# A change to a kernel

A Trainium2 kernel in Tile for eight cores. Each change is traced through the code before it is run; then its result is given, and at the end why.

## The inputs

From the reference program:

~~~python
kernel_name = 'mk_xattn_ffn_d1_seqx_r4_4d04ca'
~~~

The reference program's inputs, by name, type and shape, before any split over the cores:

~~~text
x: bfloat16 [8, 512, 256]
ctx_1024: bfloat16 [8, 512, 256]
L0_xattn_wq_w: bfloat16 [256, 256]
L0_xattn_wq_b: bfloat16 [256]
L0_xattn_wk_w: bfloat16 [256, 256]
L0_xattn_wk_b: bfloat16 [256]
L0_xattn_wv_w: bfloat16 [256, 256]
L0_xattn_wv_b: bfloat16 [256]
L0_xattn_wo_w: bfloat16 [256, 256]
L0_xattn_wo_b: bfloat16 [256]
L0_ffn_router_w: bfloat16 [8, 256]
L0_ffn_w1: bfloat16 [8, 256, 1024]
L0_ffn_w2: bfloat16 [8, 1024, 256]
~~~

## The kernel

This version passes the check below.

~~~python
import concourse.tile as tile
import concourse.bass as bass
from concourse import libnrt, mybir
F32 = mybir.dt.float32
BF = mybir.dt.bfloat16
I32 = mybir.dt.int32
U32 = mybir.dt.uint32
I16 = mybir.dt.int16
AF = mybir.ActivationFunctionType
ALU = mybir.AluOpType
AX = mybir.AxisListType
PA = libnrt.PhysicalAddress
ALL8 = ("core_a", "core_b", "hbm")
def input_shard_spec():
    return {"x": (ALL8, None, None), "ctx_1024": (ALL8, None, None)}
def kernel(tc, ins, outs):
    nc = tc.nc
    out = outs[0]
    x_d = ins["x"]
    c_d = ins["ctx_1024"]
    with (
        tc.sbuf_pool(name="const", bufs=1) as cp,
        tc.sbuf_pool(name="work", bufs=1) as wp,
        tc.psum_pool(name="ps", bufs=1) as ps,
    ):
        E = mybir.EngineType
        x_sb = cp.tile([128, 4, 256], BF, name="x_sb")
        c_sb = cp.tile([128, 4, 256], BF, name="c_sb")
        wsb = {nm: cp.tile([128, 2, 256], BF, name=nm + "_sb") for nm in ("wk", "wq", "wv", "wo")}
        def load_x(eng, dst, src, i):
            eng.dma_start(out=dst[:, 2 * i:2 * i + 2, :],
                          in_=src[0, i * 256:(i + 1) * 256, :].rearrange("(p a) d -> p a d", p=128))
        def load_w(eng, nm):
            eng.dma_start(out=wsb[nm][:], in_=ins[f"L0_xattn_{nm}_w"].rearrange("(a p) d -> p a d", p=128))
        load_x(nc.sync, x_sb, x_d, 0)
        load_x(nc.scalar, c_sb, c_d, 0)
        load_w(nc.sync, "wk")
        load_x(nc.scalar, c_sb, c_d, 1)
        load_w(nc.sync, "wq")
        nc.scalar.preload_act_table_set("natural_log_exp_and_others")
        ones = cp.tile([128, 128], BF, name="ones")
        nc.vector.memset(ones[:], 1.0)
        zeros = cp.tile([128, 512], BF, name="zeros")
        nc.vector.memset(zeros[:], 0.0)
        ident = cp.tile([128, 128], BF, name="ident")
        nc.gpsimd.affine_select(out=ident[:], in_=ones[:], pattern=[[-1, 128]], compare_op=ALU.is_equal,
                                fill=0.0, base=0, channel_multiplier=1)
        brow = cp.tile([1, 2, 256], BF, name="brow")
        bvo = cp.tile([128, 2, 256], BF, name="bvo")
        for i, nm in ((1, "wk"), (0, "wq")):
            nc.gpsimd.dma_start(out=brow[:, i, :], in_=ins[f"L0_xattn_{nm}_b"][None, :])
        load_x(nc.sync, x_sb, x_d, 1)
        load_w(nc.sync, "wv")
        load_w(nc.sync, "wo")
        for i, nm in ((2, "wv"), (3, "wo")):
            nc.sync.dma_start(out=bvo[:, i - 2, :], in_=ins[f"L0_xattn_{nm}_b"][None, :].broadcast_to([128, 256]))
        r_sb = cp.tile([8, 256], BF, name="r_sb")
        nc.sync.dma_start(out=r_sb[:], in_=ins["L0_ffn_router_w"][:, :])
        w1_sb = cp.tile([128, 8, 2, 1024], BF, name="w1_sb")
        w2_sb = cp.tile([128, 8, 8, 256], BF, name="w2_sb")
        def load_experts():
            for e in range(8):
                nc.sync.dma_start(out=w1_sb[:, e], in_=ins["L0_ffn_w1"][e].rearrange("(c p) h -> p c h", p=128))
                nc.sync.dma_start(out=w2_sb[:, e], in_=ins["L0_ffn_w2"][e].rearrange("(m p) d -> p m d", p=128))
        hm0 = cp.tile([128, 8], F32, name="hm0")
        hmask = cp.tile([128, 8], F32, name="hmask")
        nc.gpsimd.affine_select(out=hm0[:], in_=ones[:, 0:8], pattern=[[-16, 8]], compare_op=ALU.is_ge,
                                fill=0.0, base=0, channel_multiplier=1)
        nc.gpsimd.affine_select(out=hmask[:], in_=hm0[:], pattern=[[16, 8]], compare_op=ALU.is_ge,
                                fill=0.0, base=15, channel_multiplier=-1)
        epst = cp.tile([128, 1], F32, name="epst")
        nc.vector.memset(epst[:], 1e-5)
        v_aug = cp.tile([128, 4, 16, 17], BF, name="v_aug")
        nc.gpsimd.memset(v_aug[:, :, :, 16:17], 1.0)
        mone = cp.tile([128, 2], F32, name="mone")
        nc.gpsimd.memset(mone[:], -1.0)
        euler = cp.tile([128, 8], F32, name="euler")
        nc.gpsimd.memset(euler[:], 2.718281828459045)
        gatew = cp.tile([128, 8], F32, name="gatew")
        nc.gpsimd.memset(gatew[:, 0:2], 1.0)
        nc.gpsimd.memset(gatew[:, 2:8], 1e-9)
        mhalf = cp.tile([128, 2], F32, name="mhalf")
        nc.gpsimd.memset(mhalf[:], -0.5)
        triu = cp.tile([128, 128], BF, name="triu")
        nc.gpsimd.affine_select(out=triu[:], in_=ones[:], pattern=[[1, 128]], compare_op=ALU.is_gt,
                                fill=0.0, base=0, channel_multiplier=-1)
        iota0 = cp.tile([128, 512], I16, name="iota0")
        nc.gpsimd.iota(iota0[:], [[1, 512]], base=0, channel_multiplier=0, allow_small_or_imprecise_dtypes=True)
        iota8 = cp.tile([128, 8], F32, name="iota8")
        nc.gpsimd.iota(iota8[:], [[1, 8]], base=0, channel_multiplier=0, allow_small_or_imprecise_dtypes=True)
        ys = [cp.tile([128, 2, 256], BF, name=f"ys{i}") for i in range(4)]
        xsall = [cp.tile([128, 2, 768], BF, name=f"xsall{i}") for i in range(2)]
        for i in range(4):
            nc.gpsimd.memset(ys[i][:], 0.0)
        for i in range(2):
            nc.gpsimd.memset(xsall[i][:, :, 512:768], 0.0)
        def bank(shape, dt, name):
            return ps.tile(shape, dt, name=name, tag="b", bufs=3)
        def big(shape, dt, name):
            return ps.tile(shape, dt, name=name, tag="sc", bufs=2)
        def ln_stats(src):
            st = wp.tile([128, 2, 6], F32, name="st", bufs=2)
            mv = wp.tile([128, 2, 2], F32, name="mv", bufs=2)
            for a in range(2):
                nc.vector.bn_stats(out=st[:, a, :], in_=src[a])
            for a in range(2):
                nc.vector.bn_aggr(out=mv[:, a, :], in_=st[:, a, :])
            return mv
        def ln_rstd(mv, on_act, rs=None):
            if rs is None:
                rs = wp.tile([128, 2], F32, name="rs0", bufs=2)
            if on_act:
                nc.scalar.activation(rs[:], mv[:, :, 1], AF.Ln, bias=epst[:])
                nc.scalar.activation(rs[:], rs[:], AF.Exp, scale=-0.5)
            else:
                nc.vector.tensor_scalar(out=rs[:], in0=mv[:, :, 1], scalar1=1e-5, scalar2=None, op0=ALU.add)
                nc.gpsimd.tensor_tensor(out=rs[:], in0=rs[:], in1=mhalf[:], op=ALU.pow)
            return rs
        def ln_apply(src, mv, rs):
            xn = wp.tile([128, 2, 256], BF, name="xn", bufs=3)
            for a in range(2):
                nc.vector.tensor_scalar(out=xn[:, a, :], in0=src[a], scalar1=mv[:, a, 0:1], scalar2=rs[:, a:a + 1],
                                        op0=ALU.subtract, op1=ALU.mult)
            return xn
        def transpose_pair(src):
            p = bank([128, 2, 256], BF, "tpp")
            transpose_into(p, src)
            return p
        def transpose_into(p, src):
            for a in range(2):
                for c in range(2):
                    nc.tensor.transpose(p[:, c, a * 128:(a + 1) * 128], src[:, a, c * 128:(c + 1) * 128], ident[:])
        wT = {}
        def transpose_weight(nm, on_act=False):
            p = transpose_pair(wsb[nm])
            wT[nm] = cp.tile([128, 2, 256], BF, name=nm + "T")
            if on_act:
                nc.scalar.copy(wT[nm][:], p[:])
            else:
                nc.vector.tensor_copy(wT[nm][:], p[:])
        cT = cp.tile([128, 2, 512], BF, name="cT")
        kT = cp.tile([128, 2, 512], BF, name="kT")
        kz = cp.tile([128, 16, 512], BF, name="kz")
        xnT = cp.tile([128, 2, 512], BF, name="xnT")
        qT = cp.tile([128, 2, 512], BF, name="qT")
        bcol = cp.tile([128, 4], F32, name="bcol")
        rT = cp.tile([128, 2, 8], BF, name="rT")
        res = cp.tile([128, 4, 256], BF, name="res")
        def make_c(i, on_act):
            p = transpose_pair(c_sb[:, 2 * i:2 * i + 2, :])
            if on_act:
                nc.scalar.copy(cT[:, :, i * 256:(i + 1) * 256], p[:])
            else:
                nc.vector.tensor_copy(cT[:, :, i * 256:(i + 1) * 256], p[:])
        def make_bcol():
            bcp = bank([128, 4], F32, "bcp")
            for i in range(2):
                for c in range(2):
                    nc.tensor.matmul(bcp[:, 2 * i + c:2 * i + c + 1], lhsT=brow[0:1, i, c * 128:(c + 1) * 128],
                                     rhs=ones[0:1, 0:1], start=True, stop=True)
            nc.vector.tensor_copy(bcol[:], bcp[:])
        def make_k(G, on_act):
            kp = bank([128, 512], F32, "kp")
            for c in range(2):
                nc.tensor.matmul(kp[:], lhsT=wT["wk"][:, c, G * 128:(G + 1) * 128], rhs=cT[:, c, :],
                                 start=c == 0, stop=c == 1)
            if on_act:
                nc.scalar.activation(kT[:, G, :], kp[:], AF.Identity, bias=bcol[:, 2 + G:3 + G])
            else:
                nc.vector.tensor_scalar(out=kT[:, G, :], in0=kp[:], scalar1=bcol[:, 2 + G:3 + G], scalar2=None,
                                        op0=ALU.add)
        def make_kz(h):
            nc.vector.tensor_scalar(out=kz[:, h, :], in0=kT[:, h // 8, :], scalar1=hmask[:, h % 8:h % 8 + 1],
                                    scalar2=None, op0=ALU.mult)
        def q_proj(hf, Gs, on_act=False):
            for G in Gs:
                qp = bank([128, 256], F32, "qp")
                for c in range(2):
                    nc.tensor.matmul(qp[:], lhsT=wT["wq"][:, c, G * 128:(G + 1) * 128],
                                     rhs=xnT[:, c, hf * 256:(hf + 1) * 256], start=c == 0, stop=c == 1)
                if on_act:
                    nc.scalar.activation(qT[:, G, hf * 256:(hf + 1) * 256], qp[:], AF.Identity, bias=bcol[:, G:G + 1])
                else:
                    nc.vector.tensor_scalar(out=qT[:, G, hf * 256:(hf + 1) * 256], in0=qp[:],
                                            scalar1=bcol[:, G:G + 1], scalar2=None, op0=ALU.add)
        def x_src(hf):
            return [x_sb[:, 2 * hf + a, :] for a in range(2)]
        def xn_transposed(hf, xn):
            p = transpose_pair(xn)
            nc.vector.tensor_copy(xnT[:, :, hf * 256:(hf + 1) * 256], p[:])
        def make_v(a2):
            vp = bank([128, 2, 256], F32, "vp")
            for a in range(2):
                s0 = (2 * a2 + a) * 128
                for c in range(2):
                    nc.tensor.matmul(vp[:, a, :], lhsT=cT[:, c, s0:s0 + 128], rhs=wT["wv"][:, c, :],
                                     start=c == 0, stop=c == 1)
            for a in range(2):
                nc.vector.tensor_tensor(out=v_aug[:, 2 * a2 + a, :, 0:16],
                                        in0=vp[:, a, :].rearrange("p (h d) -> p h d", h=16),
                                        in1=bvo[:, 0, :].rearrange("p (h d) -> p h d", h=16), op=ALU.add)
        def make_rT():
            rTp = bank([128, 2, 8], BF, "rTp")
            for c in range(2):
                nc.tensor.transpose(rTp[:, c, :], r_sb[:, c * 128:(c + 1) * 128], ident[0:8, 0:8])
            nc.vector.tensor_copy(rT[:], rTp[:])
        scs, pts, avs, ats, rds = {}, {}, {}, {}, {}
        def qk(u):
            hf, h = divmod(u, 16)
            sc = big([128, 4, 256], F32, "sc")
            for st in range(4):
                nc.tensor.matmul(sc[:, st, :], lhsT=kz[:, h, st * 128:(st + 1) * 128],
                                 rhs=qT[:, h // 8, hf * 256:(hf + 1) * 256], start=True, stop=True)
            scs[u] = sc
        def ex(u):
            pt = wp.tile([128, 4, 256], BF, name="pt", bufs=5)
            nc.scalar.activation(pt[:], scs.pop(u)[:], AF.Exp, scale=0.25)
            pts[u] = pt
        def av(u):
            hf, h = divmod(u, 16)
            G, j = divmod(h, 8)
            if j == 0:
                avs[hf, G] = ps.tile([128, 2, 8, 17], F32, name="av", bufs=1)
                if G == 0:
                    ats[hf] = wp.tile([128, 2, 256], BF, name="at", bufs=2)
                    rds[hf] = wp.tile([128, 2, 2, 8, 1], F32, name="rd", bufs=2)
            o = avs[hf, G]
            pt = pts.pop(u)
            for a in range(2):
                for st in range(4):
                    nc.tensor.matmul(o[:, a, j, :], lhsT=pt[:, st, a * 128:(a + 1) * 128],
                                     rhs=v_aug[:, st, h, :], start=st == 0, stop=st == 3)
            if j == 7:
                rd = rds[hf][:, G]
                nc.vector.reciprocal(rd, o[:, :, :, 16:17])
                nc.vector.tensor_tensor(
                    out=ats[hf][:, :, G * 128:(G + 1) * 128].rearrange("p a (h d) -> p a h d", h=8),
                    in0=o[:, :, :, 0:16], in1=rd.broadcast_to([128, 2, 8, 16]), op=ALU.mult)
        bad = {}
        def keep_warm(b, n):
            for _ in range(n):
                nc.tensor.matmul(b[:], lhsT=zeros[:, 0:128], rhs=zeros[:], start=True, stop=True)
        def check_rows(hf, r):
            rd = rds[hf][:].rearrange("p g a h o -> p (g a h o)")
            cl = wp.tile([128, 32], F32, name="cl", bufs=2)
            ok = wp.tile([128, 32], BF, name="ok", bufs=2)
            nc.vector.tensor_scalar(out=cl[:], in0=rd, scalar1=1e-30, scalar2=1e25, op0=ALU.max, op1=ALU.min)
            okc = wp.tile([128, 1], BF, name="okc", bufs=2)
            nc.vector.scalar_tensor_tensor(out=ok[:], in0=cl[:], scalar=1.0, in1=rd, op0=ALU.mult, op1=ALU.is_equal,
                                           accum_out=okc[:])
            yield
            cnt = bank([128, 512], F32, "cnt")
            keep_warm(cnt, 2 * hf)
            nc.tensor.matmul(cnt[:, 0:1], lhsT=ones[:], rhs=okc[:], start=True, stop=True)
            toti = wp.tile([1, 1], I32, name="toti", bufs=2)
            nc.vector.tensor_scalar(out=toti[:], in0=cnt[0:1, 0:1], scalar1=-1.0, scalar2=4096.0, op0=ALU.mult, op1=ALU.add)
            yield
            bad[hf] = nc.values_load(toti[0:1, 0:1], min_val=0, max_val=4096,
                                     skip_runtime_bounds_check_because="a count of 4096 zeros and ones")
            if hf:
                keep_warm(bank([128, 512], F32, "idle"), 2)
            yield
            with tc.If(bad[hf] != 0, label=f"guard{hf}"):
                one = ps.tile([128, 512], F32, name="av", bufs=1) if hf else bank([128, 512], F32, "one")
                safe_attention(hf, one)
                redo = project(hf, r, one)
                if hf:
                    step(redo)
                else:
                    drain(redo)
            yield
        def safe_attention(hf, sc):
            tp = sc[:].bitcast(BF)[:, 0:512].rearrange("p (s t) -> p s t", s=4)
            with tc.For_i(0, 8) as j:
                for G in range(2):
                    for a in range(2):
                        nc.tensor.matmul(sc[:], lhsT=qT[:, G, hf * 256 + a * 128:hf * 256 + (a + 1) * 128],
                                         rhs=kz[:, bass.ds(j + 8 * G, 1), :].rearrange("p o s -> p (o s)"),
                                         start=True, stop=True)
                        mx = wp.tile([128, 1], F32, name="gmx")
                        nc.vector.reduce_max(out=mx[:], in_=sc[:], axis=AX.X)
                        sh = wp.tile([128, 512], F32, name="gsh")
                        nc.vector.tensor_scalar(out=sh[:], in0=sc[:], scalar1=mx[:], scalar2=0.25,
                                                op0=ALU.subtract, op1=ALU.mult)
                        prt = wp.tile([128, 2, 512], BF, name="gpr")
                        pr = prt[:, 0, :]
                        nc.gpsimd.tensor_tensor(out=pr, in0=euler[:, 0:1].broadcast_to([128, 512]), in1=sh[:],
                                                op=ALU.pow)
                        for st in range(4):
                            nc.tensor.transpose(tp[:, st, :], pr[:, st * 128:(st + 1) * 128], ident[:])
                        pt = prt[:, 1, :].rearrange("p (s t) -> p s t", s=4)
                        nc.vector.tensor_copy(pt, tp)
                        for st in range(4):
                            nc.tensor.matmul(sc[:, 0:17], lhsT=pt[:, st, :],
                                             rhs=v_aug[:, st, bass.ds(j + 8 * G, 1), :].rearrange("p o d -> p (o d)"),
                                             start=st == 0, stop=st == 3)
                        rd = wp.tile([128, 1], F32, name="grd")
                        nc.vector.reciprocal(rd[:], sc[:, 16:17])
                        nc.vector.tensor_scalar(out=ats[hf][:, a, bass.ds(j * 16 + G * 128, 16)], in0=sc[:, 0:16],
                                                scalar1=rd[:], scalar2=None, op0=ALU.mult)
        def project(hf, r, one=None):
            if "x2" not in r:
                r.update(aT=wp.tile([128, 2, 256], BF, name="aT", bufs=2),
                         x2=wp.tile([128, 2, 256], F32, name="x2", bufs=2),
                         st=wp.tile([128, 2, 6], F32, name="st", bufs=2),
                         mv=wp.tile([128, 2, 2], F32, name="mv", bufs=2),
                         rs=wp.tile([128, 2], F32, name="rs", bufs=2))
            aT, x2, st, mv, rs = (r[k] for k in ("aT", "x2", "st", "mv", "rs"))
            for a in range(2 if one is None or hf == 0 else 0):
                nc.gpsimd.tensor_tensor(out=x2[:, a, :], in0=x_sb[:, 2 * hf + a, :], in1=bvo[:, 1, :], op=ALU.add)
            if one is None:
                p = transpose_pair(ats[hf])
                nc.vector.tensor_copy(aT[:], p[:])
            else:
                p = one[:].bitcast(BF)[:, 0:512].rearrange("p (c t) -> p c t", c=2)
                transpose_into(p, ats[hf])
                nc.vector.tensor_copy(aT[:], p)
            yield
            if one is None:
                op = [bank([128, 256], F32, "op")[:] for _ in range(2)]
            else:
                op = [one[:, a * 256:(a + 1) * 256] for a in range(2)]
            for a in range(2):
                for G in range(2):
                    nc.tensor.matmul(op[a], lhsT=aT[:, G, a * 128:(a + 1) * 128], rhs=wT["wo"][:, G, :],
                                     start=G == 0, stop=G == 1)
                nc.vector.tensor_tensor(out=x2[:, a, :], in0=op[a], in1=x2[:, a, :], op=ALU.add)
                if hf == 0 or a:
                    for b in range(a if hf == 0 else 0, 2 if a else 1):
                        nc.vector.bn_stats(out=st[:, b, :], in_=x2[:, b, :])
                if a:
                    for b in range(2):
                        nc.vector.bn_aggr(out=mv[:, b, :], in_=st[:, b, :])
                    ln_rstd(mv, False, rs)
                yield
        def chain(hf, r):
            yield from project(hf, r)
            mv, rs = r["mv"], r["rs"]
            src = [r["x2"][:, a, :] for a in range(2)]
            xn = ln_apply(src, mv, rs)
            yield
            p2 = transpose_pair(xn)
            xT = wp.tile([128, 2, 256], BF, name="xT", bufs=2)
            nc.vector.tensor_copy(xT[:], p2[:])
            yield
            lp = bank([128, 2, 8], F32, "lp")
            for a in range(2):
                for c in range(2):
                    nc.tensor.matmul(lp[:, a, :], lhsT=xT[:, c, a * 128:(a + 1) * 128], rhs=rT[:, c, :],
                                     start=c == 0, stop=c == 1)
            top = wp.tile([128, 2, 8], F32, name="top", bufs=2)
            idx = wp.tile([128, 2, 8, 1], U32, name="idx", bufs=2)
            for a in range(2):
                nc.vector.max(out=top[:, a, :], in_=lp[:, a, :])
            for a in range(2):
                nc.vector.max_index(out=idx[:, a, :, 0], in_max=top[:, a, :], in_values=lp[:, a, :])
            cmp = wp.tile([128, 2, 2, 2, 8], F32, name="cmp", bufs=2)
            for q, o in ((0, ALU.is_equal), (1, ALU.is_gt)):
                nc.vector.tensor_tensor(out=cmp[:, q], in0=iota8[:, None, None, :].broadcast_to([128, 2, 2, 8]),
                                        in1=idx[:, :, 0:2, :].broadcast_to([128, 2, 2, 8]), op=o)
            mk = wp.tile([128, 2, 2, 8], BF, name="mk", bufs=2)
            cv = cmp[:].rearrange("p q a k e -> p (q a) k e")
            nc.vector.tensor_tensor(out=mk[:].rearrange("p q a e -> p (q a) e"), in0=cv[:, :, 0, :], in1=cv[:, :, 1, :],
                                    op=ALU.add)
            dl = wp.tile([128, 2, 8], F32, name="dl", bufs=2)
            nc.vector.tensor_tensor(out=dl[:], in0=top[:], in1=top[:, :, 0:1].broadcast_to([128, 2, 8]), op=ALU.subtract)
            yield
            pp = bank([128, 4, 1, 8], F32, "pp")
            for i, terms in enumerate((
                ((triu, 0, 0), (ones, 1, 0), (ones, 1, 1)),
                ((ones, 0, 0), (triu, 0, 1), (ones, 1, 0), (ones, 1, 1)),
                ((ones, 0, 0), (ones, 0, 1)),
                ((ones, 1, 0), (ones, 1, 1)),
            )):
                for j, (w, q, a) in enumerate(terms):
                    nc.tensor.matmul(pp[:, i, 0, :], lhsT=w[:], rhs=mk[:, q, a, :], start=j == 0,
                                     stop=j == len(terms) - 1)
            gk = wp.tile([128, 2, 2, 8], F32, name="gk", bufs=2)
            nc.vector.tensor_tensor(out=gk[:], in0=cmp[:, 0], in1=pp[:, 0:2].broadcast_to([128, 2, 2, 8]), op=ALU.mult)
            ni = wp.tile([1, 8], I32, name="ni", bufs=2)
            nc.vector.tensor_scalar(out=ni[:], in0=pp[0:1, 2, 0, :], scalar1=1.0, scalar2=256.0, op0=ALU.max, op1=ALU.min)
            gp = wp.tile([128, 4], F32, name="gp", bufs=2)
            nc.vector.reduce_sum(out=gp[:], in_=gk[:].rearrange("p a k e -> p (a k) e"), axis=AX.X)
            ofi = wp.tile([1, 8], I32, name="ofi", bufs=2)
            nc.vector.tensor_scalar(out=ofi[:], in0=pp[0:1, 3, 0, :], scalar1=512.0, scalar2=None, op0=ALU.min)
            r.update(ni=ni, ofi=ofi, gp=gp, dl=dl)
            d0 = wp.tile([128, 2, 512], BF, name="d0", bufs=2)
            dis = wp.tile([128, 2, 512], BF, name="dis", bufs=2)
            r.update(d0=d0, dis=dis)
            for a in range(2):
                nc.vector.tensor_scalar(out=d0[:, a, :], in0=iota0[:], scalar1=gp[:, 2 * a:2 * a + 1], scalar2=None,
                                        op0=ALU.is_equal)
                nc.vector.tensor_scalar(out=dis[:, a, :], in0=iota0[:], scalar1=gp[:, 2 * a + 1:2 * a + 2],
                                        scalar2=None, op0=ALU.is_equal)
                nc.vector.tensor_tensor(out=dis[:, a, :], in0=dis[:, a, :], in1=d0[:, a, :], op=ALU.add)
                yield
            for c in range(2):
                xg = bank([128, 512], F32, "xg")
                for a in range(2):
                    nc.tensor.matmul(xg[:], lhsT=xn[:, a, c * 128:(c + 1) * 128], rhs=dis[:, a, :],
                                     start=a == 0, stop=a == 1)
                    if hf == 0 and a == 0:
                        yield
                if c and hf:
                    nc.scalar.copy(xsall[hf][:, c, 0:512], xg[:])
                else:
                    nc.vector.tensor_copy(xsall[hf][:, c, 0:512], xg[:])
                yield
        def combine_matrix(hf, r):
            P = nc.gpsimd
            dl = r["dl"]
            if hf == 0:
                es = r["es"]
            else:
                es = wp.tile([128, 2, 8], F32, name="es", bufs=2)
                th = wp.tile([128, 2, 8], F32, name="th")
                td = wp.tile([128, 2, 8], F32, name="td")
                nc.scalar.activation(th[:], dl[:], AF.Tanh, scale=0.5)
                nc.vector.tensor_scalar(out=td[:], in0=th[:], scalar1=-1.0, scalar2=1.0, op0=ALU.mult, op1=ALU.add)
                nc.vector.reciprocal(td[:], td[:])
                nc.vector.scalar_tensor_tensor(out=es[:], in0=th[:], scalar=1.0, in1=td[:], op0=ALU.add, op1=ALU.mult)
            ew = wp.tile([128, 2, 8], F32, name="ew", bufs=2)
            P.tensor_tensor(out=ew[:], in0=es[:], in1=gatew[:, None, :].broadcast_to([128, 2, 8]), op=ALU.mult)
            h = 4
            while h:
                P.tensor_tensor(out=ew[:, :, 0:h], in0=ew[:, :, 0:h], in1=ew[:, :, h:2 * h], op=ALU.add)
                h //= 2
            zi = wp.tile([128, 2, 1], F32, name="zi", bufs=2)
            P.tensor_tensor(out=zi[:], in0=ew[:, :, 0:1], in1=mone[:].unsqueeze(2), op=ALU.pow)
            cw = wp.tile([128, 2, 2], F32, name="cw", bufs=2)
            P.tensor_tensor(out=cw[:], in0=es[:, :, 0:2], in1=zi[:].broadcast_to([128, 2, 2]), op=ALU.mult)
            cb = wp.tile([128, 2, 2], BF, name="cb", bufs=2)
            P.tensor_tensor(out=cb[:, :, 0], in0=cw[:, :, 0], in1=cw[:, :, 1], op=ALU.subtract)
            P.tensor_copy(cb[:, :, 1], cw[:, :, 1])
            yield
            gt = ps.tile([128, 4], F32, name="gt", tag="av", bufs=1)
            for b in range(4):
                for a in range(2):
                    for k, oh in enumerate(("d0", "dis")):
                        nc.tensor.matmul(gt[:, b:b + 1], lhsT=r[oh][:, a, b * 128:(b + 1) * 128], rhs=cb[:, a, k:k + 1],
                                         start=a + k == 0, stop=a + k == 2)
            gs = wp.tile([128, 4], F32, name="gs", bufs=2)
            nc.vector.tensor_copy(gs[:], gt[:])
            yield
            S = wp.tile([128, 4, 256], BF, name="S", bufs=2)
            r["S"] = S
            for b2 in range(2):
                sp = bank([128, 2, 256], BF, "sp")
                for b in range(2):
                    for a in range(2):
                        nc.tensor.transpose(sp[:, b, a * 128:(a + 1) * 128],
                                            r["dis"][:, a, (2 * b2 + b) * 128:(2 * b2 + b + 1) * 128], ident[:])
                for b in range(2):
                    g = gs[:, 2 * b2 + b:2 * b2 + b + 1]
                    if b2:
                        nc.scalar.activation(S[:, 2 * b2 + b, :], sp[:, b, :], AF.Identity, scale=g)
                    else:
                        nc.vector.tensor_scalar(out=S[:, b, :], in0=sp[:, b, :], scalar1=g, scalar2=None, op0=ALU.mult)
                yield
        def loads(eng, ap, lo, hi):
            _, vals = nc.values_load_multi_w_load_instructions(
                ap, engines=[eng.engine], min_val=lo, max_val=hi,
                skip_runtime_bounds_check_because="counts are clamped and offsets are partial sums of 512 one-hots")
            return vals
        shapes = {}
        def prep(hf, r, eng):
            n = loads(eng, r["ni"][0:1, 0:8], 1, 256)
            p = {nc.tensor: [], nc.scalar: [(256, 4)], nc.vector: [(256, 2)]}[eng]
            regs = [eng.shape_register(hf * 8 + e) for e in range(8)]
            for q in range(2):
                eng.move_shape(regs[4 * q:4 * q + 4], [[(1, n[e])] + p for e in range(4 * q, 4 * q + 4)])
            shapes[hf, eng] = regs
            if eng is nc.scalar and hf == 0:
                yield
                regs = [eng.shape_register(16 + e) for e in range(8)]
                for q in range(2):
                    eng.move_shape(regs[4 * q:4 * q + 4], [[(1, n[e]), (256, 2)] for e in range(4 * q, 4 * q + 4)])
                shapes["y"] = regs
        offs = {}
        def prep_off(hf, r, eng):
            offs[hf, eng] = loads(eng, r["ofi"][0:1, 0:8], 0, 512)
        fs = {}
        def f_x(hf, e):
            if e == 0:
                fs["x", hf, e] = xsall[hf][:, :, 0:256]
                return
            xs = wp.tile([128, 2, 256], BF, name="xs", bufs=4)
            nc.vector.tensor_copy(xs[:], xsall[hf][:, :, bass.ds(offs[hf, nc.vector][e], 256)])
            fs["x", hf, e] = xs
        def f_w1(hf, e, q):
            P, A = shapes[hf, nc.tensor][e], shapes[hf, nc.scalar][e]
            xs = fs["x", hf, e]
            if q == 0:
                fs["h", hf, e] = wp.tile([128, 8, 256], BF, name="hT", bufs=3)
            hT = fs["h", hf, e]
            hp = big([128, 4, 256], F32, "hp")
            for m in range(4):
                for c in range(2):
                    k = (4 * q + m) * 128
                    nc.tensor.matmul(hp[:, m, :].shape_from_register(P), lhsT=w1_sb[:, e, c, k:k + 128],
                                     rhs=xs[:, c, :].shape_from_register(P), start=c == 0, stop=c == 1)
            nc.scalar.activation(hT[:, 4 * q:4 * q + 4, :].shape_from_register(A), hp[:].shape_from_register(A), AF.Gelu)
        def f_w2(hf, e, ycat, copier, mid):
            P = shapes[hf, nc.tensor][e]
            hT = fs["h", hf, e]
            if hf and e == 7:
                for c, eng in ((0, nc.vector), (1, nc.scalar)):
                    yp = bank([128, 256], F32, "yp")
                    nc.tensor.matmul(yp[:], lhsT=zeros[:, 0:128], rhs=zeros[:, 0:256], start=True, stop=False)
                    for m in range(8):
                        nc.tensor.matmul(yp[:].shape_from_register(P), lhsT=w2_sb[:, e, m, c * 128:(c + 1) * 128],
                                         rhs=hT[:, m, :].shape_from_register(P), start=False, stop=m == 7)
                    dst = ycat[:, c, bass.ds(offs[hf, eng][e], 256)]
                    if c:
                        nc.scalar.copy(dst, yp[:])
                    else:
                        nc.vector.tensor_copy(dst, yp[:])
                return
            yp = bank([128, 2, 256], F32, "yp")
            for c in range(2):
                if c:
                    mid()
                for m in range(8):
                    nc.tensor.matmul(yp[:, c, :].shape_from_register(P), lhsT=w2_sb[:, e, m, c * 128:(c + 1) * 128],
                                     rhs=hT[:, m, :].shape_from_register(P), start=m == 0, stop=m == 7)
            ysb = ys[e % 4]
            if hf == 0:
                V = shapes["y"][e]
                nc.scalar.activation(ysb[:].shape_from_register(V), yp[:].shape_from_register(V), AF.Identity)
            else:
                V = shapes[hf, nc.vector][e]
                nc.vector.tensor_copy(ysb[:].shape_from_register(V), yp[:].shape_from_register(V))
            copier.tensor_copy(ycat[:, :, bass.ds(offs[hf, copier][e], 256)], ysb[:])
        def f_end(hf, r, ycat):
            y = wp.tile([128, 4, 256], BF, name="y", bufs=2)
            tps = []
            for b2 in range(2):
                tp = bank([128, 2, 256], BF, "tp")
                tps.append(tp)
            for c in range(2):
                for bb in range(4):
                    nc.tensor.transpose(tps[bb // 2][:, bb % 2, c * 128:(c + 1) * 128],
                                        ycat[:, c, bb * 128:(bb + 1) * 128], ident[:])
            nc.vector.tensor_copy(y[:, 0:2, :], tps[0][:])
            nc.scalar.copy(y[:, 2:4, :], tps[1][:])
            yield
            fo = [bank([128, 256], F32, "fo") for _ in range(2)]
            for b2 in range(2):
                for a in range(2):
                    for b in range(2 * b2, 2 * b2 + 2):
                        nc.tensor.matmul(fo[a][:], lhsT=r["S"][:, b, a * 128:(a + 1) * 128], rhs=y[:, b, :],
                                         start=b == 0, stop=b == 3)
            for a in range(2):
                nc.vector.tensor_tensor(out=res[:, 2 * hf + a, :], in0=fo[a][:], in1=r["x2"][:, a, :], op=ALU.add)
                yield
        def step(g):
            if g is not None:
                next(g, None)
        def drain(g):
            for _ in g:
                pass
        every = cp.tile([128, 8, 4, 256], BF, name="every")
        rank = nc.sync.partition_id()
        rank2 = nc.partition_id()
        exch = {}
        def send(hf):
            if "cc" not in exch:
                exch["ctx"] = tc.collective(replica_groups=[list(range(8))], shared_outs=[every[:]], sems=8)
                exch["cc"] = exch["ctx"].__enter__()
            cc = exch["cc"]
            cols = slice(2 * hf, 2 * hf + 2)
            for arm in tc.SwitchCoreId([E.Pool]):
                phys = int(arm) % 128
                chip = phys - phys % 8
                log = {p: libnrt.physical_to_logical_core_id(p, arm.node_id_4) for p in range(chip, chip + 8)}
                me = log[phys] % 8
                root = [p for p in log if log[p] == log[phys] - me][0]
                if me == 0:
                    n = {log[p] % 8: libnrt.get_dma_mask_from_physical(p, root).bit_count() for p in log if p != root}
                    if hf == 0:
                        cc.wait_entry_barrier(synchronizes=[])
                        cc.wait_inc(cc.sems[0], sum(n.values()), acquire=[every[:, 1:8, cols, :]])
                    else:
                        for r in range(1, 8):
                            cc.wait_inc(cc.sems[r], n[r], acquire=[every[:, r, cols, :]])
                else:
                    pa = PA.from_phys(root, node_id=arm.node_id_4)
                    cc.remote_dma(every[:, me, cols, :], res[:, cols, :], remote_sem=cc.sems[me if hf else 0],
                                  pid=pa.pnc, routing_id=pa.rid,
                                  dma_engine_mask=libnrt.get_dma_mask_from_physical(phys, root))
            def store(eng, r):
                src = every[:, r, cols, :] if r else res[:, cols, :]
                eng.dma_start(out=out[r, hf * 256:(hf + 1) * 256].rearrange("(p a) d -> p a d", p=128), in_=src)
            if hf == 0:
                with tc.If(rank == 0):
                    for r in range(8):
                        store(nc.sync, r)
            else:
                with tc.If(rank2 == 0):
                    for r in range(8):
                        store((nc.scalar, nc.sync, nc.gpsimd)[r % 3], r)
        def finish_exchange():
            exch["ctx"].__exit__(None, None, None)
        with tc.manual_schedule(engines={E.PE, E.Activation, E.DVE}):
            warm = bank([128, 512], F32, "warm")
            for _ in range(5):
                nc.tensor.matmul(warm[:], lhsT=ones[:], rhs=zeros[:], start=True, stop=True)
            mv = ln_stats(x_src(0))
            make_c(0, False)
            wkp = transpose_pair(wsb["wk"])
            wT["wk"] = cp.tile([128, 2, 256], BF, name="wkT")
            rs = ln_rstd(mv, True)
            xn = ln_apply(x_src(0), mv, rs)
            nc.vector.tensor_copy(wT["wk"][:], wkp[:])
            make_c(1, True)
            xn_transposed(0, xn)
            transpose_weight("wq", True)
            make_bcol()
            kp = [bank([128, 512], F32, "kp") for _ in range(2)]
            def k_first(i):
                for c in range(2):
                    nc.tensor.matmul(kp[i][:], lhsT=wT["wk"][:, c, 0:128], rhs=cT[:, c, :], start=c == 0, stop=c == 1)
            k_first(0)
            nc.vector.tensor_scalar(out=kz[:, 0, :], in0=kp[0][:], scalar1=bcol[:, 2:3], scalar2=hmask[:, 0:1],
                                    op0=ALU.add, op1=ALU.mult)
            q_proj(0, [0], True)
            k_first(1)
            nc.scalar.activation(kT[:, 0, :], kp[1][:], AF.Identity, bias=bcol[:, 2:3])
            transpose_weight("wv")
            make_kz(1)
            make_kz(2)
            qk(0)
            qk(1)
            make_kz(3)
            make_v(0)
            load_experts()
            r0, r1 = {}, {}
            c0 = chain(0, r0)
            g0, g1 = check_rows(0, r0), check_rows(1, r1)
            sc0, sm0 = (lambda: step(c0)), (lambda: step(m0))
            sg0, sg1 = (lambda: step(g0)), (lambda: step(g1))
            def gate0():
                r0["es"] = wp.tile([128, 2, 8], F32, name="es", bufs=2)
                nc.scalar.activation(r0["es"][:], r0["dl"][:], AF.Exp)
            m0 = combine_matrix(0, r0)
            pa = prep(0, r0, nc.scalar)
            ln = {}
            def ln_a():
                ln["mv"] = ln_stats(x_src(1))
                ln["rs"] = ln_rstd(ln["mv"], False)
            def ln_b():
                ln["xn"] = ln_apply(x_src(1), ln["mv"], ln["rs"])
            todo = {
                1: [lambda: make_v(1)],
                2: [lambda: make_k(1, False)],
                4: [lambda: q_proj(0, [1])],
                6: [ln_a],
                8: [ln_b],
                10: [lambda: xn_transposed(1, ln["xn"])],
                11: [lambda: q_proj(1, [0])],
                12: [lambda: q_proj(1, [1])],
                13: [lambda: transpose_weight("wo")],
                14: [make_rT],
                15: [sg0],
                16: [sc0],
                17: [sc0],
                17.5: [sg0],
                18.5: [sc0],
                19: [sg0],
                20: [sg0, sc0],
                22.5: [sc0],
                23.5: [sc0],
                25.5: [sc0, sc0, lambda: prep_off(0, r0, nc.gpsimd)],
                26: [lambda: prep_off(0, r0, nc.vector), lambda: gate0()],
                27: [sm0],
                27.5: [sc0],
                28: [sc0],
                29.5: [sc0, sc0, lambda: f_x(0, 0)],
                31.5: [lambda: drain(prep(0, r0, nc.tensor))],
                30: [lambda: step(pa)],
                31: [lambda: step(pa)],
            }
            pend = []
            for u in range(32):
                if u + 2 < 32:
                    qk(u + 2)
                ex(u)
                for f in todo.get(u + 0.5, []):
                    f()
                pend.append(u)
                if u >= 3 and (u % 8 or u < 8):
                    for _ in range(2):
                        if pend:
                            av(pend.pop(0))
                if u + 4 < 16:
                    make_kz(u + 4)
                for f in todo.get(u, []):
                    f()
            while pend:
                av(pend.pop(0))
            sg1()
            f_x(0, 1)
            ycat = [wp.tile([128, 2, 768], BF, name="ycat", bufs=2) for _ in range(2)]
            def experts(hf, side, copier):
                def at(*key):
                    for f in side.get(key, []):
                        f()
                f_w1(hf, 0, 0)
                f_w1(hf, 0, 1)
                if hf:
                    f_x(hf, 4)
                at("w1", 0)
                for e in range(8):
                    if e + 1 < 8:
                        f_w1(hf, e + 1, 0)
                        at("mid", e + 1)
                        f_w1(hf, e + 1, 1)
                        at("w1", e + 1)
                    f_w2(hf, e, ycat[hf], copier(e), lambda: at("w2m", e))
                    at("w2", e)
                    if 0 < e < 4:
                        f_x(hf, e + 4)
            c1 = chain(1, r1)
            m1 = combine_matrix(1, r1)
            e0 = f_end(0, r0, ycat[0])
            s1, sm0, sm1 = (lambda: step(c1)), (lambda: step(m0)), (lambda: step(m1))
            experts(0, {
                ("w1", 0): [sg1, s1],
                ("w1", 1): [sg1, sg1, lambda: f_x(0, 2), lambda: f_x(0, 3), s1, s1],
                ("w1", 2): [lambda: f_x(0, 4), sm0],
                ("w2", 1): [s1, sm0],
                ("mid", 3): [lambda: keep_warm(bank([128, 512], F32, "idle"), 1), s1],
                ("w2m", 2): [s1],
                ("w2", 2): [sm0],
                ("w2m", 3): [s1, s1],
                ("w2", 5): [lambda: prep_off(1, r1, nc.vector), lambda: drain(prep(1, r1, nc.scalar)),
                            lambda: drain(prep(1, r1, nc.vector))],
                ("w1", 7): [s1, s1],
                ("w2", 6): [lambda: f_x(1, 0), lambda: drain(prep(1, r1, nc.tensor)), lambda: f_x(1, 1),
                            lambda: f_x(1, 2)],
                ("w2", 7): [lambda: f_x(1, 3), sm1],
            }, lambda e: nc.gpsimd)
            drain(c1)
            prep_off(1, r1, nc.gpsimd)
            se0 = lambda: step(e0)
            experts(1, {
                ("w2", 1): [se0, lambda: prep_off(1, r1, nc.scalar)],
                ("w2", 2): [se0, se0, se0, lambda: send(0)],
                ("w2", 3): [sm1],
                ("w2", 4): [sm1],
                ("w2", 5): [sm1, lambda: drain(m1)],
            }, lambda e: nc.vector if e > 5 else nc.gpsimd)
            drain(f_end(1, r1, ycat[1]))
            send(1)
            finish_exchange()
~~~

## The check

Each version is built for the chip and then run in the instruction-level simulator with its race detector on. The run must end, and the outputs must be finite and agree with the reference within bounds. A version can fail by a data race, a semaphore race, a deadlock, NaN or inf, wrong values, a read of memory that it has not written, or a refusal by the build. The simulator fills memory that was never written with NaN and refuses most reads of bytes that still belong to an earlier tile. Tile gives a tile its slot at its first write; tiles of one tag take their slots in the order in which the code first writes them, while other ready work may be reordered; a deadlock over slots is found when the kernel is built. The race detector takes semaphore waits and drains, with what follows from them, as order. Queue order serves between TensorE's matmuls and transposes, except in the row-tile case below; on another engine it does not order a compute instruction's write after an earlier compute instruction's read, whatever the distance. It also counts as data races, when nothing orders them, two engines on one PSUM bank and 32-partition quadrant, reads included; two matmuls from different row tiles of one tiling mode into one bank and quadrant; and two Pool instructions in which different Q7 cores both read or both write the same 16 partitions, the cores being counted from each operand's start partition. A wait on an engine's compute instruction covers its earlier compute instructions. Most reads of SBUF or PSUM bytes last written under another tensor's name are refused, padding included.

## Change 1, to the kernel above

~~~diff
--- before.py
+++ after.py
@@ -452,7 +452,7 @@
                                             r["dis"][:, a, (2 * b2 + b) * 128:(2 * b2 + b + 1) * 128], ident[:])
                 for b in range(2):
                     g = gs[:, 2 * b2 + b:2 * b2 + b + 1]
-                    if b2:
+                    if b2 and hf == 0:
                         nc.scalar.activation(S[:, 2 * b2 + b, :], sp[:, b, :], AF.Identity, scale=g)
                     else:
                         nc.vector.tensor_scalar(out=S[:, b, :], in0=sp[:, b, :], scalar1=g, scalar2=None, op0=ALU.mult)
@@ -733,12 +733,13 @@
                 ("w2m", 2): [s1],
                 ("w2", 2): [sm0],
                 ("w2m", 3): [s1, s1],
+                ("w2", 4): [sm1],
                 ("w2", 5): [lambda: prep_off(1, r1, nc.vector), lambda: drain(prep(1, r1, nc.scalar)),
                             lambda: drain(prep(1, r1, nc.vector))],
                 ("w1", 7): [s1, s1],
                 ("w2", 6): [lambda: f_x(1, 0), lambda: drain(prep(1, r1, nc.tensor)), lambda: f_x(1, 1),
                             lambda: f_x(1, 2)],
-                ("w2", 7): [lambda: f_x(1, 3), sm1],
+                ("w2", 7): [lambda: f_x(1, 3)],
             }, lambda e: nc.gpsimd)
             drain(c1)
             prep_off(1, r1, nc.gpsimd)
@@ -746,9 +747,7 @@
             experts(1, {
                 ("w2", 1): [se0, lambda: prep_off(1, r1, nc.scalar)],
                 ("w2", 2): [se0, se0, se0, lambda: send(0)],
-                ("w2", 3): [sm1],
-                ("w2", 4): [sm1],
-                ("w2", 5): [sm1, lambda: drain(m1)],
+                ("w1", 0): [sm1, sm1, sm1],
             }, lambda e: nc.vector if e > 5 else nc.gpsimd)
             drain(f_end(1, r1, ycat[1]))
             send(1)
~~~

### Trace

1. The diff, in order:
   - In `combine_matrix`, `if b2:` becomes `if b2 and hf == 0:`. For hf=1 the second pair of S blocks is scaled on VectorE instead of ScalarE (PSUM `sp`, tag "b"; SBUF `gs`, `S`).
   - In `experts(0, ...)`, `("w2", 4): [sm1]` is added.
   - `sm1` leaves `("w2", 7)` of `experts(0)`.
   - In `experts(1, ...)`, three `sm1` and `drain(m1)` leave `("w2",3..5)`, and `("w1", 0): [sm1, sm1, sm1]` is added. Touched: `gt` (tag "av", one slot), `gs`, two `sp` (tag "b", three slots), `S`.

2. Is either new key a duplicate that replaces another entry? The first dict holds w1 0, 1, 2, 7; w2 1, 2, 5, 6, 7; mid 3; w2m 2, 3. The second holds w2 1 and 2. Neither new key collides. `at("w1", 0)` runs in `experts` after `f_x(hf, 4)`.

3. Does `r1["dl"]` exist when the first `sm1` runs? The yields of `chain(1)` are: aT (1), two projections (2, 3), xn (4), xT (5), dl (6), d0/dis for a=0 (7) and a=1 (8), then xg (9, 10). `r.update(ni=ni, ofi=ofi, gp=gp, dl=dl)` runs in step 7.
   The `s1` calls add up as follows: w1 0 gives 1, w1 1 gives 3, w2 1 gives 4, mid 3 gives 5, w2m 2 gives 6, and w2m 3 gives 8. After these comes e=4, whose `at("w2", 4)` runs `sm1`. So dl, d0 and dis are already in `r1`, and no KeyError arises.

4. Step count of `m1`: the yields come after cb (1), gs (2), b2=0 (3) and b2=1 (4). The calls now are one plus three, which is four. Nothing follows the last yield, so the removed `drain(m1)` carried no work. All four blocks of S are written before `f_end(1)` reads `r["S"]`.

5. First step at its new place: ScalarE writes `th` from `dl`, VectorE writes `td` and `es`, and Pool makes `ew`, `zi`, `cw`, `cb`. `es` has two slots, and hf=0 took the first in `gate0`; `ew`, `zi`, `cw` and `cb` likewise have two. `th` and `td` have one slot each and are written only for hf=1. Hence no slot wait can arise here. The Tanh sits among Gelus, as it did at w2 7, and every operand is SBUF, so Pool stays legal.

6. Can `gt` block on tag "av"? Its earlier holders in order are the four attention tiles, the guard-1 `one` (w1 1 of `experts(0)`), and hf=0's `gt` (sm0 at w2 1, after cb at 27 and the hf=0 order: 27 gives cb).
   The sm0 places need a recount: 27 is step 1, w1 2 is step 2 (gt), and w2 1 and w2 2 are steps 3 and 4. So gt0 is written at w1 2 and read by its `gs` copy there, long before `experts(1)`. The slot is free.

7. Do the PE matmuls of `gt` wait on something later in an ordered queue? They need cb, whose chain is ScalarE, VectorE and Pool work issued at w2 4 of `experts(0)`. None of it depends on `experts(1)`. The Pool copies into `ycat[0]` depend on earlier yp evacuations and registers from `prep_off(0, ...)`. No cycle forms.

8. Tag "b" with three slots, at w1 0: xg tiles and yp of `experts(0)` have readers already issued. sp0 is written by four transposes and read by two VectorE ops; sp1 is treated the same. Then yp for e=0 follows, with its VectorE copy. At w2 1 two `tp` tiles are live together and at w2 2 two `fo`, each pair with its readers directly behind. At most two are held when the next is wanted, so no slot deadlock.

9. Is the VectorE form legal for b2=1? `S[:, b, :]` would be the wrong destination.
   The else branch reads `nc.vector.tensor_scalar(out=S[:, b, :], in0=sp[:, b, :], scalar1=g, ...)`. With b2=1, b runs over 0 and 1, so it writes S[:,0] and S[:,1] again, scaled by gs[:,2] and gs[:,3]. S[:,2] and S[:,3] are never written for hf=1. The removed ScalarE path wrote `S[:, 2 * b2 + b, :]`.

10. This corrects step 4: only blocks 0 and 1 get bytes, and with the data of blocks 2 and 3. `f_end(1)` reads `lhsT=r["S"][:, b, a * 128:(a + 1) * 128]` for b=2 and 3. The hf=1 S takes the second of two slots, and hf=0 holds the first, so nothing wrote those bytes under this tile. They are fill, NaN in the simulator, or a refused read.

11. Which failure is met first? The matmul with b=2 reads SBUF bytes no instruction wrote, on every schedule and every core. The overwritten blocks 0 and 1 would give wrong values only later. The forecast is a read of unwritten memory, with NaN in `fo` as the neighbouring description of the same fault.

Verdict before the run: it reads memory that it has not written, or goes out of bounds (chance of passing: 2 in 100).

### Result

The version read memory that it had not written, or went out of bounds.

~~~text
concourse.bass_interp.WorkerFailure: Worker process crashed during simulation: 3 (exit code 1)
Worker 3 raised RuntimeError: Attempt to read data for sbuf tensor S_1947 (id: 207) accessed memory that's uninitialized
~~~

## Trying a fix

Steps 9 and 10 found this fault. The message names `S_1947`, read uninitialized on worker 3: the hf=1 tile whose blocks 2 and 3 the else branch never writes, since it writes `S[:, b, :]`. The repair must index that output by `2 * b2 + b`, keeping VectorE.

~~~diff
--- before.py
+++ after.py
@@ -456,5 +456,5 @@
                         nc.scalar.activation(S[:, 2 * b2 + b, :], sp[:, b, :], AF.Identity, scale=g)
                     else:
-                        nc.vector.tensor_scalar(out=S[:, b, :], in0=sp[:, b, :], scalar1=g, scalar2=None, op0=ALU.mult)
+                        nc.vector.tensor_scalar(out=S[:, 2 * b2 + b, :], in0=sp[:, b, :], scalar1=g, scalar2=None, op0=ALU.mult)
                 yield
         def loads(eng, ap, lo, hi):
~~~

With the output at `2 * b2 + b`, the two VectorE passes write all four blocks of S before `f_end(1)` reads them, and for b2=0 the index is unchanged. The first fault may have hidden an ordering fault from the earlier `sm1` calls. The four steps still suffice, `gt` follows the guard's `one` on tag "av", and each `sp` has its readers directly behind, so that risk looks small. Chance of passing: 88 in 100.

The patched version passed the check.

The run confirms that writing all four blocks of S clears the read fault, and that the moved `sm1` calls raise no fault in the simulator; the patched version was not run on a chip. The patch cures the fault, adds no order and gives up no part of the change.

## Why change 1 failed

The rule that decides the case, that most reads may not meet bytes which no instruction wrote, comes from the check and its message. In the original kernel `if b2:` kept the else branch to b2=0, where b and `2 * b2 + b` are equal, so its short index did no harm.

A chip would be harmed too (not run): the code gives blocks 0 and 1 the wrong data and leaves 2 and 3 holding whatever was there.

The trace in hindsight. The forecast before the first run was right, by the real cause. Step 9 decided it, with the write index against b2=1; step 10 followed it to the read. False: step 4, "All four blocks of S are written before `f_end(1)` reads"; only blocks 0 and 1 are, as step 10 corrected. Step 6's first placing of hf=0's `gt`, "sm0 at w2 1", is false too, as its own recount says: it is written at w1 2. Step 8's "At most two are held when the next is wanted" holds only for tiles whose readers are not yet issued: at w2 2 the lines of `f_end(0)` hold two `fo`, while `yp` of e=2 may still await its reader, so three can be held; that reader is issued already, so no deadlock follows. The patched version, which keeps the moved `sm1` calls, settles the doubts of steps 5 to 8 for the simulator.

To carry over. When a change widens the condition under which a branch runs, recompute every index in that branch for the newly admitted loop values, the destination as well as the source and scale.
